# A change to a kernel

A Trainium2 kernel in raw Bass. Each change is traced through the code before it is run; then its result is given, and at the end why.

## The inputs

From the reference program:

~~~python
kernel_name = 'mk_recurrent_d1_jaxref_r8_3e0b0f'
~~~

The reference program's inputs, by name, type and shape:

~~~text
L0_attn_x: float32 [8, 512, 128]
L0_attn_Wq: float32 [128, 128]
L0_attn_Wk: float32 [128, 128]
L0_attn_Wv: float32 [128, 128]
L0_attn_Wo: float32 [128, 128]
L0_attn_compressibility: float32 [16, 1, 1]
L0_attn_phase_threshold: float32 [16, 1, 1]
L0_ffn_norm1_w: float32 [128]
L0_ffn_norm2_w: float32 [128]
L0_ffn_wq: float32 [128, 128]
L0_ffn_wk: float32 [128, 128]
L0_ffn_wv: float32 [128, 128]
L0_ffn_wo: float32 [128, 128]
L0_ffn_router_w: float32 [128, 8]
L0_ffn_sh_gate: float32 [128, 256]
L0_ffn_sh_up: float32 [128, 256]
L0_ffn_sh_down: float32 [256, 128]
L0_ffn_e_gate: float32 [8, 128, 256]
L0_ffn_e_up: float32 [8, 128, 256]
L0_ffn_e_down: float32 [8, 256, 128]
~~~

## The kernel

This version passes the check below. Parts that the changes do not touch are left out, as marked.

~~~python
import concourse.bass as bass
from concourse import mybir
from contextlib import ExitStack
B, L, D = 8, 512, 128
H, HD = 16, 8
E, F = 8, 256
NE = E + 1
NT = L // 128
NG = H // 4
VW = 12
NFH = F // 128
PAIRS = [(0, 2), (0, 0), (0, 1), (1, 0), (1, 1), (2, 0)]
COPIES = {"Q": (slice(0, 3), slice(3, 5), slice(5, 6)), "K": (slice(1, 6, 2), slice(2, 5, 2), slice(0, 1))}
HP = H // 2
HALF = 64
ROW_ADD = HD * len(PAIRS)
RUNS = {"X": (0, 2), "W": (2, 4), "Y": (4, 6), "Z": (6, 8)}
PADDED = 4
MASKED = -10000.0
NEVER = -1e30
STAGE1 = [(g, "all", [j]) for g in range(NG) for j in range(NT)]
STAGE2 = [(g, kind, js) for g in range(NG) for kind, js in (("first", [0]), ("second", [1]), ("rest", [3, 2]))]
ATTENTION = STAGE1 + STAGE2
N1, UNITS = len(STAGE1), len(ATTENTION)
SLOTS = 4
def width(n):
    _g, kind, js = ATTENTION[n]
    return L if kind == "all" else sum(L - 128 * j for j in js)
# ... lines 29 to 38 stand in the diff
spread(MAX["Z"], {5: 3, 6: 4, 7: 4, 8: 5})
PLACES[3].insert(2, "outT")
PLACES[5].insert(2, "maxT_Y")
PLACES[9] += ["maxT_Z"]
PLACES[16] += ["hT", "xnT"]
PLACES[17] += ["Q2"]
PLACES[18] += ["K2"]
PLACES[19] += ["V2", ("oT2", 0)]
PLACES[20] += [("oT2", 1), ("oT2", 2)]
PLACES[21] += [("oT2", 3)]
PLACES[22] += ["ctxT2"]
PLACES[23] += ["proj2"]
PLACES[25] += ["Q1"]
PLACES[26] += ["h2T"]
PLACES[27] += ["logits", "K1"]
PLACES[EXPERT] += ["suffix"]
PLACES[EXPERT + 1] += [("oT1", 0), "combT", ("oT1", 1)]
PLACES[EXPERT + 3] += [("oT1", 2), ("oT1", 3)]
spread(MAX["X"], {EXPERT + e: n for e, n in enumerate((0, 0, 5, 4, 4, 3))})
spread(MAX["W"], {EXPERT + 5 + e: n for e, n in enumerate((2, 6, 6, 2))})
PLACES[EXPERT + 4].insert(2, "V1")
PLACES[EXPERT + 4].insert(4, "ctxT1")
# ... lines 61 to 84 stand in the diff
        self.total = [(len(self.order) + 1) // 2, len(self.order) // 2]
        self.before = before
    def __call__(self, name):
        n = self.at[name]
        return n % 2, self.before[n % 2] + n // 2
    def row(self, it):
        later = Uses.__new__(Uses)
# ... lines 92 to 99 stand in the diff
O_USES = (2 * NG // 2 + 1, 2 * NG // 2)
WEIGHED = 2 * len(STAGE2)
DOWNS = NE + 1
DEPTH = 3
SPLIT_STEPS = 8
STORED = 3 * 2 * 16
def program(nc, x, par, n1w, n2w, w1, w2, router, w_gu, w_dn, out):
    dt, ALU, ACT, AX = mybir.dt, mybir.AluOpType, mybir.ActivationFunctionType, mybir.AxisListType
    fp32, fp32r, bf16 = dt.float32, dt.float32r, dt.bfloat16
    ctx_ = ExitStack()
    with ctx_:
        def sb(name, shape, t=fp32):
            return ctx_.enter_context(nc.sbuf_tensor(name, shape, t))
        def sem(name):
            return ctx_.enter_context(nc.semaphore(name))
# ... lines 115 to 156 left out
        count = {run: 2 * (p1 - p0) * NT for run, (p0, p1) in RUNS.items()}
        mh = {run: sb("mh" + run, [128, 2, n], bf16) for run, n in count.items()}
        mT = {run: sb("mT" + run, [2 * n, 128], bf16) for run, n in count.items()}
# ... lines 160 to 198 left out
        S = [pb("S0", 1024), pb("S1", 1024)]
# ... lines 200 to 202 left out
        m_full, m_read = [sem("m_full0"), sem("m_full1")], [sem("m_read0"), sem("m_read1")]
# ... lines 204 to 214 left out
        max_ready = {run: sem("max_ready" + run) for run in RUNS}
# ... lines 216 to 218 left out
        row_in = {run: sem("row_in" + run) for run in RUNS}
# ... lines 220 to 237 left out
        def read(u, name):
            k, n = u(name)
            return m_read[k], n + 2
# ... lines 241 to 243 left out
        def wait_apart(engine, semaphore, value):
            engine.wait_ge(semaphore, value)
            engine.sem_inc(passed, 1)
# ... lines 247 to 250 left out
        def store_part(engine, name, i, part):
            at = COPIES[name[0]][part]
            copies = len(range(*at.indices(len(PAIRS))))
            for r in range(2):
                engine.dma_start(scratch[name][r, at].rearrange("c p n -> p c n"),
                                 parts[i % 2][HALF * r:HALF * r + HALF, part:part + 1, :].broadcast_to([HALF, copies, L]))\
                    .then_inc(stored[name], 16)
        def load_stack(engine, name, bt):
            engine.wait_ge(stored[name], (bt + 1) * STORED)
            if name == "K2" and (not isinstance(bt, int) or bt > 0):
# ... lines 261 to 267 left out
        def _(sp):
            sp.dma_start(xin[:, :, :], x_t[0]).then_inc(xin_in, 16)
            sp.dma_start(pars[:, :, :], par).then_inc(par_in, 16)
            sp.dma_start(n1s[:, :], n1w).then_inc(n_in, 16)
            sp.dma_start(n2s[:, :], n2w).then_inc(n_in, 16)
            sp.dma_start(rts[:, :], router).then_inc(w_in, 16)
            def restack(name, i, bt):
                sp.wait_ge(parts_ready, bt * 4 + i + 1)
                for part in range(3):
                    store_part(sp, name, i, part)
                load_stack(sp, name, bt)
            def maxima_rows(run):
                per, (p0, p1) = count[run] // 2, RUNS[run]
                for part in range(2):
                    for r in range(2):
                        at, i = HALF * r + ROW_ADD + part, 2 * part + r
                        sp.dma_start(stack["Q2"][at:at + 1, p0:p1, :].rearrange("o h (t n) -> o (h t) n", n=128),
                                     mT[run][i * per:(i + 1) * per, :]).then_inc(row_in[run], 16)
            def prepare(u, bt, it=None):
                if it is None:
                    for i, name in enumerate(("Q2", "K2")):
                        for part, (ready, value) in enumerate((read(u, name), (second_part, i + 1), (parts_ready, i + 1))):
                            wait_apart(sp, ready, value)
                            store_part(sp, name, i, part)
                    for name in ("Q2", "K2"):
                        load_stack(sp, name, bt)
                else:
                    for k in range(2):
                        wait_apart(sp, s_full[k], it * S_USES + N1)
                    restack("Q2", 0, bt)
                    restack("K2", 1, bt)
                    for k in range(2):
                        wait_apart(sp, s_full[k], it * S_USES + UNITS)
# ... lines 301 to 307 stand in the diff
                    for i, name in ((2, "Q1"), (3, "K1")):
                        sp.wait_ge(parts_ready, i + 1)
                        for part in range(3):
                            store_part(sp, name, i, part)
            def spread_weights(u, it):
                wait_apart(sp, *read(u, "combT"))
                sp.dma_start(weights_of, cT[:, :]).then_inc(cb_stored, 16)
                wait_apart(sp, cb_stored, it * 16 + 16)
                for e in range(E):
                    sp.dma_start(CB[:, e, :], weights_of[e:e + 1, :].broadcast_to([128, L])).then_inc(cb_full[e], 16)
            def store(u, it, name):
                wait_apart(sp, *read(u, name))
                sp.dma_start(out_t[bass.ds(it, 1)].rearrange("o p t d -> (o p) t d"), xres[:, :, :]).then_inc(written, 16)
                wait_apart(sp, written, it * 16 + 16)
            def row(u, it, following):
                if following:
                    wait_apart(sp, xn_ready, it + 1)
                    sp.dma_start(xin[:, :, :], x_t[bass.ds(it + 1, 1)].rearrange("o p t d -> (o p) t d")).then_inc(xin_in, 16)
# ... lines 326 to 334 stand in the diff
                if it == 0:
                    sp.wait_ge(setup, 2)
                    for name in ("Q1", "K1"):
                        load_stack(sp, name, 0)
                if following:
                    prepare(u, it + 1, it)
                else:
                    spread_weights(u, it)
                    store(u, it, "outL")
            sp.wait_ge(kset, 4)
            prepare(FIRST, 0)
            for it in range(B):
                row(ROWS[it], it, it < B - 1)
        @block.gpsimd
        def _(pool):
            g = nc.gpsimd
# ... lines 351 to 368 left out
            def split_steps(u, name, bt, following):
                i = ("Q2", "K2", "Q1", "K1").index(name)
                s, p, c = split[i % 2], parts[i % 2], bt * SPLIT_STEPS + 2 * i - 4
                wait_apart(pool, *read(u, name))
# ... lines 373 to 380 left out
            def weigh_expert(it, e):
                k, c = score_use(it, 2 * (EXPERT + e) + 1)
# ... lines 383 to 387 left out
            def row(u, it, following):
# ... lines 389 to 391 left out
                wait_apart(pool, *read(ROWS[it - 1] if it else FIRST, "V1"))
                if it > 0:
                    wait_apart(pool, *full(ROWS[it - 1] if it else FIRST, "suffix"))
# ... lines 395 to 397 left out
                for n in range(N1, UNITS):
                    if following and n == 18:
                        steps = split_steps(u, "Q2", it + 1, True)
                    if following and n == 21:
                        steps = split_steps(u, "K2", it + 1, True)
                    if following and 18 <= n < 24:
                        next(steps)
                for e in range(1, NE - 1):
                    if following and e < 3:
# ... lines 407 to 414 left out
            for name in ("Q1", "K1"):
                for _step in split_steps(FIRST, name, 0, False):
# ... lines 417 to 420 left out
        def _(act):
# ... lines 422 to 432 left out
            def evacuate(u, name, dst, **scale):
                k, _n = u(name)
                act.wait_ge(*full(u, name))
                a.activation(dst, M[k][0:dst.shape[0], 0:dst.shape[-1]], ACT.Identity, **scale).then_inc(m_read[k], 1)
# ... lines 437 to 441 left out
            def projection(u, name, bt):
                i = ("Q2", "K2", "Q1", "K1").index(name)
                k, _n = u(name)
                scale = {"Q2": {"scale": HD ** -0.5}, "Q1": {"scale": qs1[:, :]}}.get(name, {})
                if i >= 2:
                    act.wait_ge(stored[("Q2", "K2")[i - 2]], (bt + 1) * STORED)
                elif not isinstance(bt, int) or bt > 0:
                    act.wait_ge(stored[("Q1", "K1")[i]], bt * STORED)
# ... lines 450 to 452 left out
            def take(u, name, bt):
                if name[:5] == "maxT_":
                    evacuate(u, name, mT[name[5]][:, :])
                elif name == "xnT":
                    evacuate(u, name, xnT[:, :])
                elif name == "hT":
                    evacuate(u, name, hT[:, :], scale=n1s[:, :])
                elif name == "h2T":
                    k, _n = u(name)
                    act.wait_ge(*full(u, name))
                    a.activation(h2T[:, :], M[k][:, :], ACT.Identity, scale=n2s[:, :])
                    a.activation(h2hi[:, :], M[k][:, :], ACT.Identity, scale=n2s[:, :]).then_inc(m_read[k], 1)
                elif name in ("ctxT2", "ctxT1"):
                    evacuate(u, name, ctxT[:, :])
                elif name == "proj1":
                    evacuate(u, name, sT[:, :], scale=0.5)
                elif name in ("V2", "V1"):
                    copy_v(u, name, V2 if name == "V2" else V1)
                elif name in ("Q2", "K2", "Q1", "K1"):
                    projection(u, name, bt)
            def acc_out(it, G):
                k, _c = acc_use(it, G)
                last = NT * G + NT - 1 if G < NG else N1 + 3 * (G - NG) + 2
                act.wait_ge(pv_done, it * UNITS + last + 1 + SLOTS)
                a.activation(OS[:, G % NG, :], O[k][:, :], ACT.Copy).then_inc(o_read[k], 1)
            def weights(it, n, q):
# ... lines 479 to 486 left out
                a.activation(PT[:, n % SLOTS, 2 * q * w:2 * q * w + 2 * w].rearrange("p (r n) -> p r n", r=2),
                             S[k][:, :].rearrange("p (r n) -> p r n", r=2)[:, :, 0:w],
                             ACT.Exp if n < N1 else ACT.Sigmoid).then_inc(s_read[k], 1)
            def row(u, it, following):
                bt = it + 1
                outs = {**{NT * G + NT + (2 if G < NG - 1 else 1): G for G in range(NG)}, **{N1 + 3 * g + 6: NG + g for g in range(NG - 2)},
                        UNITS - 1: 2 * NG - 2}
                for n in range(2, UNITS):
                    names = u.places[n]
                    weights(it, n, 0)
                    for name in names[:len(names) // 2]:
                        take(u, name, bt)
                    weights(it, n, 1)
                    if n == N1 + 6:
# ... lines 501 to 503 left out
                    for name in names[len(names) // 2:]:
                        take(u, name, bt)
                    if n == 24:
                        act.wait_ge(*read(u, "proj2"))
                        for t in range(NT):
                            a.activation(h2t[:, t, :], x1[:, t, :], ACT.Square, accum_out=ssum[:, t:t + 1]).then_inc(squared, 1)
                act.wait_ge(*read(u, "logits"))
                a.activation(lp[:, :, :], ld[:, :, :], ACT.Sigmoid).then_inc(exps_ready, 1)
                a.activation(lq[:, :, :], ld[:, :, :], ACT.Sigmoid, scale=-1.0).then_inc(exps_ready, 1)
                for e in range(NE):
                    k, c = score_use(it, 2 * (EXPERT + e))
# ... lines 515 to 521 left out
                    for name in u.places[EXPERT + e]:
                        take(u, name, bt)
# ... lines 524 to 526 left out
                if following:
                    a.activation(warm[:, :], n1s[:, :], ACT.Exp)
                    for q in range(2):
                        weights(it + 1, 0, q)
                    take(u, "maxT_W", bt)
                    for q in range(2):
                        weights(it + 1, 1, q)
                act.wait_ge(out_scaled, it + 1)
                a.activation(gT[:, :], O[0][:, :], ACT.Tanh, scale=0.5).then_inc(o_read[0], 1)
            tau()
            act.wait_ge(n_in, 32)
            for n in FIRST.places:
                for name in FIRST.places[n]:
                    if name == "Q1":
                        act.wait_ge(tau_step, 5)
                        a.activation(pt[7][:, 0:H], pt[6][:, 0:H], ACT.Sigmoid).then_inc(tau_step, 1)
# ... lines 543 to 549 stand in the diff
                        act.wait_ge(gu_in, 32)
                        for i in range(2):
                            a.activation(wgu_hi[:, :, i * F:i * F + F], gu_raw[i], ACT.Copy).then_inc(gu_hi, 1)
# ... lines 553 to 558 stand in the diff
        def _(dve):
            v = nc.vector
            steps = [0]
            def step(ins, apart=False):
                ins.then_inc(dve_step, 1)
                steps[0] += 1
                if apart:
                    wait_apart(dve, dve_step, steps[0])
                else:
                    dve.wait_ge(dve_step, steps[0])
            def norm_stats(bt):
                dve.wait_ge(xin_in, bt * 16 + 16)
                for t in range(NT):
                    last = v.bn_stats(stats[:, t, :], xin[:, t, :])
                step(last, apart=True)
# ... lines 574 to 578 left out
                inverse_root(rinv[:, 0:2, :], root[:, 0:2, :], newton[:, :, :])
            def inverse_root(y, x, t):
                step(v.tensor_scalar(y.bitcast(dt.int32), x.bitcast(dt.int32), 1, None, ALU.logical_shift_right))
                step(v.tensor_scalar(y.bitcast(dt.int32), y.bitcast(dt.int32), -1.0, 1597463007.0, ALU.mult, ALU.add))
                for _i in range(3):
                    step(v.tensor_tensor(t, y, x, ALU.mult))
                    step(v.scalar_tensor_tensor(t, t, -0.5, y, ALU.mult, ALU.mult))
                    step(v.scalar_tensor_tensor(y, t, 1.5, y, ALU.add, ALU.mult))
            def norm_apply(bt):
                for dst, i, ready in ((ht, 1, h_ready), (xn, 0, xn_ready)):
                    for t in range(NT):
                        last = v.tensor_scalar(dst[:, t, :], xin[:, t, :], mv[:, t, 0:1], rinv[:, i, t:t + 1],
                                               ALU.subtract, ALU.mult)
                    last.then_inc(ready, 1)
            def maximum(u, name):
                _m, h, t = name
# ... lines 595 to 602 stand in the diff
                src = nmax[:, :, p0:p1, :].rearrange("p r h t -> p r (h t)")
                hi, lo = (dst[:, part, :].rearrange("p (r n) -> p r n", r=2) for part in range(2))
                step(v.tensor_copy(hi, src))
                v.tensor_tensor(lo, src, hi, ALU.subtract).then_inc(ready, 1)
            def attention_out(u, name, t):
                k, _n = u((name, t))
                w = M[k][:, :].rearrange("p (g q c) -> p (g q) c", g=NG, c=32)
                dve.wait_ge(*full(u, (name, t)))
                if name == "oT1":
                    step(v.tensor_tensor(dsum[:, t, :], w[:, :, HD], dcorr[:, t, :], ALU.add))
                    v.tensor_tensor(corr[:, t, :].rearrange("p (h d) -> p h d", h=H), w[:, :, 0:HD],
                                    corr[:, t, :].rearrange("p (h d) -> p h d", h=H), ALU.add).then_inc(m_read[k], 1)
                    step(v.reciprocal(rden[:, t, :], dsum[:, t, :]))
                    dve.wait_ge(*read(u, (name, t)))
                    v.tensor_tensor(ctxs[:, t, :].rearrange("p (h d) -> p h d", h=H),
# ... lines 618 to 629 left out
            def router(u, it):
# ... lines 631 to 633 left out
                step(v.tensor_reduce(lsum[:, :], lp[:, :, :], AX.X, ALU.add))
# ... lines 635 to 639 left out
                v.tensor_tensor(dtop[:, :], top[:, :, 0], top[:, :, 1], ALU.subtract).then_inc(gap_ready, 1)
                for t in range(NT):
                    last = v.max_index(topi[:, t, :], top[:, t, :], lp[:, t, :])
                step(last)
                step(v.tensor_copy(topf[:, :, :], topi[:, :, :]))
            def combine(it):
                dve.wait_ge(top_ready, it + 1)
                for i, half in ((0, 0.5), (1, -0.5)):
                    last = v.tensor_scalar(wtop[:, i, :], wgap[:, :], half, 0.5, ALU.mult, ALU.add)
                step(last)
                shape = [128, NT, E]
                for i, dst in ((0, lp), (1, lq)):
                    step(v.tensor_tensor(dst[:, :, :], iota_f[:, :].unsqueeze(1).broadcast_to(shape),
                                         topf[:, :, i:i + 1].broadcast_to(shape), ALU.is_equal))
                    step(v.tensor_tensor(dst[:, :, :], dst[:, :, :], wtop[:, i, :].unsqueeze(2).broadcast_to(shape), ALU.mult))
# ... lines 655 to 661 stand in the diff
                        dve.wait_ge(*read(u, "suffix"))
                    attention_out(u, *name)
                elif name == "proj2":
                    dve.wait_ge(*full(u, name))
                    dve.wait_ge(carried, it + 1)
                    v.tensor_tensor(x1[:, :, :].rearrange("p t d -> p (t d)"), M[k][:, :],
                                    x1[:, :, :].rearrange("p t d -> p (t d)"), ALU.add).then_inc(m_read[k], 1)
                elif name == "logits":
                    dve.wait_ge(*full(u, name))
                    lg = M[k][:, 0:NT * E].rearrange("p (t e) -> p t e", t=NT)
                    step(v.tensor_reduce(lmax[:, :], lg, AX.X, ALU.max))
                    v.tensor_tensor(ld[:, :, :], lg, lmax[:, :].unsqueeze(2).broadcast_to([128, NT, E]),
                                    ALU.subtract).then_inc(m_read[k], 1)
                    router(u, it)
                elif name == "suffix":
                    dve.wait_ge(*full(u, name))
                    v.tensor_tensor(corr[:, :, :].rearrange("p t (h d) -> p t h d", h=H),
                                    M[k][:, :].rearrange("p (t h d) -> p t h d", t=NT, h=H),
                                    cneg[:, :].unsqueeze(1).unsqueeze(3).broadcast_to([128, NT, H, HD]),
                                    ALU.mult).then_inc(m_read[k], 1)
                elif name in ("outT", "outL"):
                    dve.wait_ge(*full(u, name))
                    dve.wait_ge(xres_in, it * 16)
                    v.tensor_tensor(xres[:, :, :].rearrange("p t d -> p (t d)"), M[k][:, :],
                                    xres[:, :, :].rearrange("p t d -> p (t d)"), ALU.add).then_inc(m_read[k], 1)
                elif name == "combT":
                    dve.wait_ge(*full(u, name))
                    v.tensor_copy(cT[:, :], M[k][0:E, :]).then_inc(m_read[k], 1)
            def out_by_s(it):
                dve.wait_ge(down_done, (it + 1) * DOWNS + DEPTH)
                dve.wait_ge(*read(ROWS[it], "proj1"))
# ... lines 693 to 696 left out
            last_of = {run: max(n for n, names in PLACES.items() if MAX[run][-1] in names) for run in ("X", "W")}
# ... lines 698 to 701 left out
                step(v.tensor_tensor(bsplit[:, 2, :], pt[5][:, 0:H], bsplit[:, 1, :], ALU.subtract))
                step(v.tensor_tensor(bparts[:, :, :], bparts[:, :, :], bsplit[:, :, :], ALU.mult))
                step(v.tensor_reduce(brow[:, :], bparts[:, :, :].rearrange("p a (h r) -> p h a r", r=2), AX.XY, ALU.add))
                step(v.tensor_scalar(never[:, :], below[:, :], NEVER, None, ALU.mult))
                v.tensor_copy(stack["Q1"][:, :, :], brow[:, :].unsqueeze(2).broadcast_to([128, HP, L])).then_inc(setup, 1)
                dve.wait_ge(counted, 2)
                v.tensor_copy(iota_f[:, :], iota_i[:, :])
                step(v.tensor_copy(rest_f[:, :], rest_i[:, :]))
                dve.wait_ge(tau_step, 6)
                step(v.scalar_tensor_tensor(cneg[:, :], pt[7][:, 0:H], 1.0, pt[7][:, 0:H], ALU.subtract, ALU.mult))
                step(v.tensor_tensor(dcorr[:, :, :], rest_f[:, :].unsqueeze(2).broadcast_to([128, NT, H]),
                                     cneg[:, :].unsqueeze(1).broadcast_to([128, NT, H]), ALU.mult))
                step(v.tensor_scalar(dcorr[:, :, :], dcorr[:, :, :], -2.5e-7, None, ALU.add))
            def row(u, it, following):
                bt = it + 1
# ... lines 717 to 724 stand in the diff
                        out_by_s(it - 1)
                    if n == 1 and it > 0:
# ... lines 727 to 733 stand in the diff
                    norm_apply(bt)
                for n in range(N1, UNITS):
                    weigh(it, n, 0)
                    for name in u.places[n]:
                        if name != "logits":
                            take(u, it, name)
                    if n == 24:
                        dve.wait_ge(squared, (it + 1) * NT)
                        step(v.tensor_scalar(root[:, 2, :], ssum[:, :], 1.0 / D, 1e-6, ALU.mult, ALU.add))
                        inverse_root(rinv[:, 2, :], root[:, 2, :], newton[:, 0, :])
                        for t in range(NT):
                            last = v.tensor_scalar(h2t[:, t, :], x1[:, t, :], rinv[:, 2, t:t + 1], None, ALU.mult)
                        last.then_inc(h2_ready, 1)
                    if n == 26:
                        dve.wait_ge(*read(u, "h2T"))
                        v.tensor_tensor(h2lo[:, :], h2T[:, :], h2hi[:, :], ALU.subtract).then_inc(h2r_ready, 1)
                    weigh(it, n, 1)
                take(u, it, "logits")
                for e in range(NE):
                    work = u.places[EXPERT + e]
                    early = len(work) * 4 // 6 if e > 1 else 2
                    if e > 0:
                        for name in work[:early]:
                            take(u, it, name)
                    k, c = score_use(it, 2 * (EXPERT + e))
                    k2, c2 = score_use(it, 2 * (EXPERT + e) + 1)
                    dve.wait_ge(s_read[k], c + 2)
                    dve.wait_ge(s_full[k2], c2 + 1)
                    v.tensor_tensor(AB[e % DEPTH], AB[e % DEPTH], S[k2][:, :], ALU.mult).then_inc(s_read[k2], 1)
                    if e == 0:
                        take(u, it, "suffix")
                        combine(it)
                    if e > 0:
                        for name in work[early:]:
# ... lines 768 to 774 stand in the diff
                                AB[(NE - 1) % DEPTH].rearrange("p (f n) -> p f n", f=NFH),
                                CB[:, E - 1, :].unsqueeze(1).broadcast_to([128, NFH, L]), ALU.mult).then_inc(routed_last, 1)
                if not following:
                    out_by_s(it)
                    out_gated(it)
                    take(u, it + 1, "outL")
            for k in range(2):
                dve.sem_inc(m_read[k], 1)
                dve.sem_inc(s_read[k], 1)
            norm_stats(0)
            norm_apply(0)
            dve.wait_ge(tau_step, 2)
            v.tensor_scalar(pt[2][:, :], pt[1][:, :], 1.0, None, ALU.add).then_inc(tau_step, 1)
            v.memset(V2[:, :, :, :], 0.0)
            step(v.memset(V1[:, :, :, :], 0.0))
            v.memset(V2[:, :, :, HD:HD + 1], 1.0)
            v.memset(V1[:, :, :, HD:HD + 1], 1.0).then_inc(setup, 1)
            for i, name in enumerate(("Q2", "K2")):
                s, p = split[i], parts[i]
                dve.wait_ge(*read(FIRST, name))
# ... lines 795 to 799 left out
            step(v.tensor_scalar(pt[4][:, :], pt[2][:, :], -1.0, None, ALU.add))
            step(v.tensor_scalar(pt[5][:, :], pt[4][:, :], 0.0, None, ALU.is_equal))
            step(v.tensor_tensor(pt[6][:, :], pt[4][:, :], pt[5][:, :], ALU.add))
            step(v.reciprocal(pt[6][:, :], pt[6][:, :]))
            step(v.tensor_tensor(pt[6][:, :], pt[6][:, :], pt[3][:, :], ALU.mult))
            step(v.tensor_tensor(pt[6][:, :], pt[6][:, :], pt[5][:, :], ALU.add))
            step(v.tensor_tensor(pt[6][:, :], pt[6][:, :], pt[1][:, :], ALU.mult))
            step(v.scalar_tensor_tensor(pt[6][:, :], pars[:, 0, :], 0.0, pt[6][:, :], ALU.max, ALU.add))
            step(v.tensor_scalar(pt[6][:, :], pt[6][:, :], 1e-6, None, ALU.add))
            step(v.reciprocal(pt[5][:, :], pt[6][:, :]))
            step(v.tensor_scalar(pt[3][:, :], pt[5][:, :], 2.0, None, ALU.mult))
            v.tensor_scalar(qs1[:, :], pt[3][:, H:H + 1], HD ** -0.5, None, ALU.mult).then_inc(scaled, 1)
            step(v.scalar_tensor_tensor(pt[4][:, :], pars[:, 1, :], -1.0, pt[3][:, :], ALU.mult, ALU.mult))
            v.scalar_tensor_tensor(pt[6][:, :], pt[3][:, :], MASKED, pt[4][:, :], ALU.mult, ALU.add).then_inc(tau_step, 1)
            for k in range(2):
                v.memset(O[k][:, :], 0.0).then_inc(o_read[k], 1)
# ... lines 816 to 826 stand in the diff
        def _(pe):
            t_ = nc.tensor
            order, current = [], [None]
            def begin(u, name):
                if u is not current[0]:
                    assert current[0] is None or order == current[0].order
                    order.clear()
                    current[0] = u
                order.append(name)
                assert u.order[len(order) - 1] == name, (name, u.order[len(order) - 1])
                k, _n = u(name)
                pe.wait_ge(*free(u, name))
                return k
            def transposed(u, name, src):
                k = begin(u, name)
                for t in range(NT):
# ... lines 843 to 852 left out
            def maximum(u, name):
                k = begin(u, name)
                _m, h, t = name
                a, hp = HALF * (h % 2), h // 2
                if u is not FIRST and (name in MAX["X"] or name in MAX["W"]):
                    t_.matmul(M[k][:, :], stack["Q2"][:, hp, t * 128:t * 128 + 128], KX[:, h % 2, hp, :],
                              start=True, stop=True).then_inc(m_full[k], 1)
                    return
                t_.matmul(M[k][:, :], stack["Q2"][a:a + ROW_ADD, hp, t * 128:t * 128 + 128], stack["K2"][a:a + ROW_ADD, hp, :],
                          start=True, stop=True).then_inc(m_full[k], 1)
            def maxima_T(u, name, src, ready, n):
                pe.wait_ge(ready, n + 1)
                k = begin(u, name)
                t_.matmul(M[k][0:src.shape[1] * src.shape[2], 0:128], src[:, :, :], identb[:, :], start=True, stop=True)\
                    .then_inc(m_full[k], 1)
# ... lines 868 to 872 left out
            def scores(it, n, q):
# ... lines 874 to 876 left out
                key, query = ("K2", "Q2") if n < N1 else ("K1", "Q1")
                hp, at = 2 * g + q, 0
                if n >= N1:
# ... lines 880 to 883 left out
                for j in js:
                    i0 = 0 if n < N1 else 128 * j
                    for r in range(2):
                        rows = slice(HALF * r, HALF * r + HALF)
                        last = t_.matmul(S[k][:, 512 * r + at:512 * r + at + L - i0],
                                         stack[key][rows, hp, 128 * j:128 * j + 128],
                                         stack[query][rows, hp, i0:L], start=n < N1, stop=True, skip_group_check=n >= N1)
                    at += L - i0
                last.then_inc(s_full[k], 1)
            def with_v(it, n, half=None):
                g, _kind, js = ATTENTION[n]
                G, V, w = (g, V2, width(n)) if n < N1 else (NG + g, V1, width(n))
# ... lines 896 to 898 left out
                if n >= N1:
                    pe.wait_ge(weighed, it * WEIGHED + 2 * (n - N1) + 2)
# ... lines 901 to 903 left out
                at = 0
                for j in js:
                    i0, i1 = (128 * j if n >= N1 else 0, L) if half is None else (half * L // 2, (half + 1) * L // 2)
                    if n < N1:
                        at = i0
                    for q in range(4):
                        last = t_.matmul(O[k][32 * q:32 * q + VW, i0:i1], V[:, j, 4 * g + q, :],
                                         PT[:, n % SLOTS, w * q + at:w * q + at + i1 - i0],
                                         start=(j == 0), stop=(NT - 1 in js and j == js[-1] and half != 0))
                    at += i1 - i0
                if half != 0:
                    last.then_inc(pv_done, 1)
            def second_product(it, e):
                if e == 0:
                    pe.wait_ge(o_read[0], it * O_USES[0] + NG + 1)
                    k, c = score_use(it, 2 * EXPERT + 1)
# ... lines 920 to 929 left out
            def expert(it, e):
                for i in range(2):
                    k, c = score_use(it, 2 * (EXPERT + e) + i)
                    pe.wait_ge(s_read[k], c + 1)
                    for f in range(NFH):
                        cols = slice(i * F + f * 128, i * F + f * 128 + 128)
                        dst = S[k][:, f * 512:f * 512 + 512]
                        t_.matmul(dst, wgu_hi[:, e, cols], h2hi[:, :], start=True, stop=False)
                        t_.matmul(dst, wgu_hi[:, e, cols], h2lo[:, :], start=False, stop=False)
                        last = t_.matmul(dst, wgu_lo[:, e, cols], h2hi[:, :], start=False, stop=True)
                        if f == NFH - 1:
                            last.then_inc(s_full[k], 1)
                        yield
                if e >= 2:
                    yield from second_product(it, e - 2)
            def wait_read(u, earlier, name):
                if u(earlier)[0] != u(name)[0]:
# ... lines 947 to 954 stand in the diff
                        else:
                            pe.wait_ge(stacked_KX, bt * 32)
# ... lines 957 to 963 stand in the diff
                elif name == "hT":
                    pe.wait_ge(h_ready, bt + 1)
                    transposed(u, name, ht)
                elif name in ("Q2", "K2", "Q1", "K1"):
                    if name == "Q2":
                        if u is FIRST:
                            pe.wait_ge(w_in, 48)
                        wait_read(u, "hT", name)
                    if name == "Q1":
                        wait_read(u, "xnT", name)
                    w, src = (w2s, hT) if name[1] == "2" else (w1s, xnT)
                    projected(u, name, w[:, 0 if name[0] == "Q" else 1, :], src)
                elif name in ("V2", "V1"):
                    projected_v(u, name, (w2s if name == "V2" else w1s)[:, 2, :], hT if name == "V2" else xnT)
                elif name[0] in ("oT2", "oT1"):
# ... lines 979 to 1026 left out
            def first_scores(it):
                pe.wait_ge(stacked["K2"], (it + 1) * 32)
                pe.wait_ge(row_in["X"], (it + 1) * 64)
                for q in range(2):
                    scores(it, 0, q)
            def row(u, it, following):
                v_at = {n: n - 2 for n in range(2, N1 + 2)} | {n: n - 3 for n in range(N1 + 3, UNITS)}
                for name in u.places[1]:
                    work(u, it, name)
                for n in range(2, UNITS):
                    if n == N1 - 1:
                        pe.wait_ge(setup, 2)
                    for run, (p0, _p1) in RUNS.items():
                        if n == NT * (p0 // 2) and n:
                            pe.wait_ge(row_in[run], (it + 1) * 64)
                    if n == N1:
                        for name in ("Q1", "K1"):
                            pe.wait_ge(stacked[name], (it + 1) * 32)
                    names = u.places[n]
                    for i in range(4):
                        if i % 2 == 0:
                            scores(it, n, i // 2)
                        elif v_at.get(n, N1) < N1 and v_at[n] % NT > 0:
# ... lines 1050 to 1052 left out
                        for name in names[len(names) * i // 4:len(names) * (i + 1) // 4]:
                            work(u, it, name)
                with_v(it, UNITS - 3)
                pe.wait_ge(h2r_ready, it + 1)
                for e in range(NE):
                    names = u.places[EXPERT + e]
                    steps = 6 if e >= 2 else 4
                    for i, _step in enumerate(expert(it, e)):
                        if e == 0 and i < 2:
                            with_v(it, UNITS - 2 + i)
                        for name in names[len(names) * i // steps:len(names) * (i + 1) // steps]:
                            work(u, it, name)
                if following:
                    first_scores(it + 1)
                for _step in second_product(it, NE - 2):
                    pass
                if following:
                    work(u, it, "maxT_W")
                    for q in range(2):
                        scores(it + 1, 1, q)
                    for name in ROWS[it + 1].places[0]:
                        work(ROWS[it + 1], it + 1, name)
                for t in range(NT):
                    last = t_.matmul(O[0][:, t * 128:t * 128 + 128], x1[:, t, :], ident[:, :], start=False, stop=False)
                last.then_inc(down_done, 1)
                for _step in second_product(it, NE - 1):
                    pass
                if not following:
                    work(u, it, "outL")
                    assert order == u.order
# ... lines 1083 to 1092 stand in the diff
                work(ROWS[0], 0, name)
            for it in range(B):
                row(ROWS[it], it, it < B - 1)
_INS = ["x", "par", "n1w", "n2w", "w1", "w2", "router", "w_gu", "w_dn"]
def kernel(L0_attn_x, L0_attn_Wq, L0_attn_Wk, L0_attn_Wv, L0_attn_Wo, L0_attn_compressibility, L0_attn_phase_threshold,
           L0_ffn_norm1_w, L0_ffn_norm2_w, L0_ffn_wq, L0_ffn_wk, L0_ffn_wv, L0_ffn_wo, L0_ffn_router_w,
           L0_ffn_sh_gate, L0_ffn_sh_up, L0_ffn_sh_down, L0_ffn_e_gate, L0_ffn_e_up, L0_ffn_e_down):
    import numpy as np
    import concourse.bacc as bacc
    from concourse import mybir as mb
    from concourse.bass_utils import run_bass_kernel_spmd
    def per_head(v):
        v = np.asarray(v).reshape(H)
        return np.concatenate([np.broadcast_to(v, (128, H)), np.repeat(v, HD)[channels, None]], axis=1)
    channels = np.arange(D).reshape(HP, 2, HD).transpose(1, 2, 0).reshape(D)
# ... lines 1108 to 1130 left out
~~~

## The check

Each version is built for the chip and then run in the instruction-level simulator with its race detector on. The run must end, and the outputs must be finite and agree with the reference within bounds. A version can fail by a data race, a semaphore race, a deadlock, NaN or inf, wrong values, a read of memory that it has not written, or a refusal by the build. The simulator fills memory that was never written with NaN and refuses most reads of bytes that still belong to an earlier tile.

## Change 1, to the kernel above

~~~diff
--- before.py
+++ after.py
@@ -29,10 +29,10 @@
 MAX = {run: [("max", 2 * hp + r, t) for hp in range(*pairs) for t in range(NT) for r in range(2)] for run, pairs in RUNS.items()}
 EXPERT, END = UNITS, UNITS + NE
 PLACES = {n: [] for n in range(END + 1)}
-def spread(work, counts, places=PLACES):
+def spread(work, counts):
     at = 0
     for n, count in counts.items():
-        places[n] += work[at:at + count]
+        PLACES[n] += work[at:at + count]
         at += count
     assert at == len(work)
 spread(MAX["Y"], {0: 1, 1: 3, 2: 4, 3: 4, 4: 4})
@@ -61,24 +61,15 @@
 PLACES[EXPERT + 5].insert(2, "proj1")
 PLACES[EXPERT + 6].insert(2, "maxT_X")
 PLACES[END] += ["maxT_W", "outL"]
-CLOSING, OPENING = MAX["W"][:8], [("own", h, t) for _m, h, t in MAX["W"][8:]]
-LATE = {"maxT_W", *MAX["W"][8:]}
 START = PLACES | {16: ["hT"], 18: ["K2", "xnT"], UNITS - 1: PLACES[UNITS - 1] + ["V1"],
                   EXPERT + 4: [w for w in PLACES[EXPERT + 4] if w != "V1"],
                   EXPERT + 5: [w for w in PLACES[EXPERT + 5] if w not in MAX["W"]],
-                  EXPERT + 6: CLOSING[:1] + ["maxT_X"] + CLOSING[1:], EXPERT + 7: [], EXPERT + 8: []}
-OPEN = PLACES | {n: [] for n in range(N1)}
-spread(OPENING, {0: 2, 1: 3, 2: 3}, OPEN)
-spread(MAX["Y"], {2: 2, 3: 4, 4: 5, 5: 5}, OPEN)
-spread(MAX["Z"], {6: 4, 7: 4, 8: 4, 9: 4}, OPEN)
-OPEN[3].insert(1, "maxT_W0")
-OPEN[6].insert(2, "maxT_Y")
-OPEN[10] += ["maxT_Z"]
+                  EXPERT + 6: MAX["W"][:1] + ["maxT_X"] + MAX["W"][1:], EXPERT + 7: [], EXPERT + 8: []}
 AHEAD = {"xnT", "hT", "Q2", "K2", "V2", "Q1", "K1", "V1", "maxT_X", *MAX["X"], "maxT_W", *MAX["W"]}
 class Uses:
-    def __init__(self, own, following, before=(0, 0), behind=True, places=PLACES, without=()):
+    def __init__(self, own, following, before=(0, 0), behind=True, places=PLACES):
         here = {"outT": own and behind, "outL": own and not following}
-        self.places = {n: [w for w in work if w not in without and here.get(w, following if w in AHEAD else own)]
+        self.places = {n: [w for w in work if here.get(w, following if w in AHEAD else own)]
                        for n, work in places.items()}
         self.order = [w for n in sorted(self.places) for w in self.places[n]]
         self.at = {name: n for n, name in enumerate(self.order)}
@@ -92,8 +83,8 @@
         later.places, later.order, later.at, later.total = self.places, self.order, self.at, self.total
         later.before = tuple(b + it * t for b, t in zip(self.before, self.total))
         return later
-FIRST = Uses(False, True, without=LATE, places=START)
-ROW0 = Uses(True, True, FIRST.total, behind=False, places=OPEN)
+FIRST = Uses(False, True, places=START)
+ROW0 = Uses(True, True, FIRST.total, behind=False)
 LOOP = Uses(True, True, tuple(f + r for f, r in zip(FIRST.total, ROW0.total)))
 ROWS = [ROW0] + [LOOP.row(it - 1) for it in range(1, B - 1)] + [Uses(True, False, LOOP.row(B - 2).before)]
 S_USES = UNITS + NE
@@ -301,7 +292,7 @@
                     spread_weights(u, it)
                     restack("Q1", 2, bt)
                     restack("K1", 3, bt)
-                for run in ("X",) if it is None else ("X", "W"):
+                for run in ("X", "W"):
                     wait_apart(sp, *read(u, "maxT_" + run))
                     maxima_rows(run)
                 if it is None:
@@ -326,9 +317,6 @@
                 if it > 0:
                     store(u, it - 1, "outT")
                 sp.dma_start(xres[:, :, :], x_t[bass.ds(it, 1)].rearrange("o p t d -> (o p) t d")).then_inc(xres_in, 16)
-                if it == 0:
-                    wait_apart(sp, *read(u, "maxT_W0"))
-                    maxima_rows("W")
                 for run in ("Y", "Z"):
                     wait_apart(sp, *read(u, "maxT_" + run))
                     maxima_rows(run)
@@ -543,7 +531,8 @@
                         act.wait_ge(scaled, 1)
                     if name == "V2":
                         act.wait_ge(setup, 1)
-                    take(FIRST, name, 0)
+                    if name != "maxT_W":
+                        take(FIRST, name, 0)
                     if name == "V2":
                         act.wait_ge(tau_step, 3)
                         a.activation(pt[3][:, :], pt[2][:, :], ACT.Ln).then_inc(tau_step, 1)
@@ -553,6 +542,8 @@
             for n in range(2):
                 for q in range(2):
                     weights(0, n, q)
+                if n == 0:
+                    take(FIRST, "maxT_W", 0)
             for it in range(B):
                 row(ROWS[it], it, it < B - 1)
         @block.vector
@@ -595,8 +586,8 @@
                 k, _n = u(name)
                 dve.wait_ge(*full(u, name))
                 v.tensor_reduce(nmax[:, h % 2, h // 2, t:t + 1], M[k][:, :], AX.X, ALU.max, negate=True).then_inc(m_read[k], 1)
-            def maxima_parts(u, run, blocks):
-                dst, ready = mh[run], max_ready[run]
+            def maxima_parts(u, run):
+                blocks, dst, ready = MAX[run], mh[run], max_ready[run]
                 for b in blocks[-2:]:
                     dve.wait_ge(*read(u, b))
                 p0, p1 = RUNS[run]
@@ -655,7 +646,7 @@
                 v.tensor_tensor(comb[:, :, :], lp[:, :, :], lq[:, :, :], ALU.add).then_inc(comb_ready, 1)
             def take(u, it, name):
                 k, _n = u(name)
-                if name[0] in ("max", "own"):
+                if name[0] == "max":
                     maximum(u, name)
                 elif name[0] in ("oT1", "oT2"):
                     if name == ("oT1", 0):
@@ -717,8 +708,6 @@
                 for n in range(N1):
                     for name in u.places[n]:
                         take(u, it, name)
-                    if OPENING[-1] in u.places[n]:
-                        maxima_parts(u, "W", OPENING)
                     if it == 0 and n == 10:
                         constants()
                     if n == 0 and it > 0:
@@ -727,7 +716,7 @@
                         out_gated(it - 1)
                     for run in ("Y", "Z"):
                         if MAX[run][-1] in u.places[n]:
-                            maxima_parts(u, run, MAX[run])
+                            maxima_parts(u, run)
                 if following:
                     norm_stats(bt)
                     dve.wait_ge(carried, it + 1)
@@ -768,7 +757,7 @@
                             take(u, it, name)
                     for run in last_of:
                         if following and EXPERT + e == last_of[run]:
-                            maxima_parts(u, run, MAX[run])
+                            maxima_parts(u, run)
                 dve.wait_ge(s_read[1], it * S_USES + S_USES + 1)
                 dve.wait_ge(cb_full[E - 1], it * 16 + 16)
                 v.tensor_tensor(AB[(NE - 1) % DEPTH].rearrange("p (f n) -> p f n", f=NFH),
@@ -816,11 +805,10 @@
             dve.wait_ge(shaped, 4)
             step(v.tensor_copy(identb[:, :], ident[:, :]))
             dve.sem_inc(down_done, DEPTH)
-            for name in MAX["X"]:
-                maximum(FIRST, name)
-            maxima_parts(FIRST, "X", MAX["X"])
-            for name in CLOSING:
-                maximum(FIRST, name)
+            for run in ("X", "W"):
+                for name in MAX[run]:
+                    maximum(FIRST, name)
+                maxima_parts(FIRST, run)
             for it in range(B):
                 row(ROWS[it], it, it < B - 1)
         @block.tensor
@@ -947,8 +935,8 @@
                     pe.wait_ge(*read(u, earlier))
             def work(u, it, name):
                 bt = it + 1
-                if name[0] in ("max", "own"):
-                    if name == MAX["X"][0] and name[0] == "max":
+                if name[0] == "max":
+                    if name == MAX["X"][0]:
                         pe.wait_ge(stacked["Q2"], (bt + 1) * 32)
                         if u is FIRST:
                             pe.wait_ge(stacked["K2"], 32)
@@ -957,7 +945,7 @@
                     maximum(u, name)
                 elif name[:5] == "maxT_":
                     run = name[5]
-                    maxima_T(u, name, mh[run], max_ready[run], bt if run in ("X", "W") and name[6:] != "0" else it)
+                    maxima_T(u, name, mh[run], max_ready[run], bt if run in ("X", "W") else it)
                 elif name == "xnT":
                     pe.wait_ge(xn_ready, bt + 1)
                     transposed(u, name, xn)
@@ -1083,10 +1071,12 @@
             pe.wait_ge(shaped, 4)
             for n in FIRST.places:
                 for name in FIRST.places[n]:
-                    work(FIRST, -1, name)
+                    if name != "maxT_W":
+                        work(FIRST, -1, name)
             pe.wait_ge(dn_in, 16)
             pe.wait_ge(pv_done, SLOTS)
             first_scores(0)
+            work(FIRST, -1, "maxT_W")
             for q in range(2):
                 scores(0, 1, q)
             for name in ROWS[0].places[0]:
~~~

### Trace

1. Hunks in order.
   - `spread`: loses its `places` argument and writes `PLACES`.
   - `START`: `CLOSING`, `OPENING`, `LATE` and `OPEN` go; `START[EXPERT+6]` takes all 16 W blocks.
   - `Uses`: loses `without`; `FIRST` and `ROW0` are built without it, so the counts on M[0]/M[1] change.
   - SP `prepare`: always does runs X and W (`mT["W"]`, `stack["Q2"]`, `row_in["W"]`).
   - SP `row`: loses the it == 0 W rows.
   - ACT: skips maxT_W in the FIRST loop and takes it after `weights(0, 0, q)`.
   - DVE: `maxima_parts` takes `MAX[run]`; "own" goes; the opening reduces X, then W.
   - PE: "own" and the "0" suffix go; maxT_W is issued after `first_scores(0)`.

2. Names first. `CLOSING`, `OPENING`, `LATE`, `OPEN` and `maxT_W0` appear in no printed line afterwards. Both `maxima_parts` callers in `row` pass `(u, run)`, and so does the opening. The remaining `spread` calls use two arguments. Nothing dangles in the printed code.

3. Use order of `FIRST` (UNITS = 28 = EXPERT, N1 = 16). hT, Q2, K2, xnT, V2, Q1, K1, V1 are indices 0 to 7. The X blocks in EXPERT+2 to +5 number 5+4+4+3 = 16, indices 8 to 23. `START[EXPERT+6]` gives W[0] = 24, maxT_X = 25, W[1..15] = 26 to 40. END gives maxT_W = 41; outL is filtered because `own` is False. The total is 42, split (21, 21). EXPERT+5 drops its two W blocks, and +7 and +8 are empty, so each W block occurs once.

4. Does PE meet the assertion in `begin`? Its loop skips only maxT_W. `first_scores(0)` uses S and never calls `begin`. Then `work(FIRST, -1, "maxT_W")` appends index 41, which is `u.order[41]`. The next call comes from `ROWS[0].places[0]`, where `order == current[0].order` holds with 42 names. The START dict keeps PLACES' ascending keys, so loop order equals sorted order.

5. M semaphore values. `read` gives `m_read[k] >= n + 2`, and DVE adds one to each at the start. maxT_W is k = 1, n = 20, so its read is awaited at 22: one initial, twenty earlier reads, then ACT's own. ROW0's first name has k = 0, n = 21, and slot 0 reaches 1 + 21 = 22 once W[15] is read. The body of `free` is not printed, but its counts come from the same `Uses`.

6. Could ACT and DVE increments on one `m_read` swap? maxT_X is on slot 1, and W[2] (index 27) is the next use there. PE's `pe.wait_ge(*free(u, name))` holds W[2] until ACT has evacuated maxT_X. DVE meanwhile reads W[1] on slot 0. For maxT_W the previous slot-1 use is W[14], index 39, and PE waits for it; the later slot-1 use is in ROW0 and waits for ACT. Each increment therefore has one possible place.

7. `maxima_parts(FIRST, "W")` reads nmax that 16 reductions wrote. The Trainium skill's page on VectorE says the drain does not make a same-engine read-after-write safe. Here `for b in blocks[-2:]` waits for W[14] on slot 1 and W[15] on slot 0. Those counts contain every earlier read on both slots, so all 16 writes are complete. After `step(...)` orders hi, the lo subtraction carries `then_inc(ready, 1)`.

8. `max_ready["W"]`: the opening makes it 1. PE's maxT_W in FIRST has it = -1, bt = 0, and waits for 1. Row 0's `last_of["W"]` is EXPERT+8 and makes it 2; PE's maxT_W there has bt = 1 and waits for 2. A middle row, it = 3, waits for 5 and finds 1 + 4. Row 6 is the last that follows: it waits for 8 and gets 8. Y and Z keep `it`, with one increment per row. Row 0 now also uses PLACES for these: Y is 1+3+4+4+4 = 16 blocks with maxT_Y at n = 5, after the parts at n = 4; maxT_Z at 9 follows Z's last block at 8.

9. Is there a cycle in the opening? PE needs `row_in["X"] >= 64`. SP issues the X rows after maxT_X and before its W wait, so these arrive. PE issues scores of unit 0 and then waits `max_ready["W"] >= 1`, which DVE reaches without any W transpose. ACT runs `weights(0, 0, q)` on the already issued scores and then takes maxT_W. PE's `scores(0, 1, q)` needs S freed by `weights(0, 0, q)`, which ACT performs before waiting for maxT_W. SP gets 22 on `m_read[1]`, issues the W rows, then stores Q1 and K1. Could those later stores be needed before? PE asks for stacked Q1/K1 only at n == N1. ACT's FIRST Q1/K1 projections wait for stored Q2/K2, and those stores precede both row runs. The pool's `split_steps` middle is left out, but maxT_W does not wait on the pool's opening `split_steps` in any printed line. No cycle closes.

10. Removed waits: SP lost `wait_apart(sp, *read(u, "maxT_W0"))` together with its DMAs, and gains the maxT_W wait in `prepare`. Four W DMAs add 64. PE waits 64 × (it + 1) at n = NT × (2//2) = 4. Row 0 finds its 64 from the opening; row 1 finds 128 from row 0's `prepare`; row 7 asks 512 and gets 8 × 64. The wait demands the full total of the issued DMAs, so partial completions cannot meet it.

11. Do the W DMAs overlap a reader of `stack["Q2"]`? They write partitions 48, 49, 112 and 113, hp 2 and 3. Scores of units 0 to 3 read hp 0 and 1. Unit 4 is behind the wait of step 10. FIRST's W matmuls read partitions a to a+47 only, as do row 0's Y and Z blocks. The full-height matmul applies only to X and W outside FIRST, much later. The regions are disjoint.

12. Reuse of mT and mh. ACT's first write of `mT["W"]` has no earlier user; its [32, 128] destination matches 2 × 16 rows of mh. SP's DMAs read it after `m_read[1] >= 22`. ACT rewrites it at the end of row 0, after scores that PE issued behind `row_in["W"] >= 64`. DVE rewrites `mh["W"]` at row 0's last expert, long after ACT's read of the transpose. Nothing is read before it is written.

13. PSUM and ACT. The maxT_W matmul goes to M[1] while ACT reads S or DVE reads M[0], which are different tensors. The Identity between two Exps is a cheap function that the Trainium skill's ScalarE page puts in every set. The 32-row Identity evacuation from PSUM to SBUF is legal.

14. Row 0 without "own": DVE walks n = 0 to 15 over Y and Z names, calls `constants()` at n = 10, and SP's `setup` wait sits after the Z rows at place 9. ACT starts at n = 2, and places 0 and 1 hold only Y blocks, so it skips nothing of its own. LOOP's `before` comes from the new totals.

15. Weighing: the riskiest new access is SP's W row write into `stack["Q2"]` from `mT["W"]` at the opening. `wait_apart(sp, *read(u, "maxT_W"))` closes its source side, and `pe.wait_ge(row_in[run], (it + 1) * 64)` its reader side. Orders, counts and waits agree on all five engines where printed, so the forecast is that the version passes, the remaining risk lying in omitted lines.

Verdict before the run: it passes the check (chance of passing: 93 in 100).

### Result

The version passed the check. It also gave the right result on a Trainium2 chip.

## Why change 1 passed

A near version failed with a data race:

~~~text
PsumBankConflict: PSUM bank conflict (core 0): DVE READ(M0) and the earlier PE WRITE(M0) both use PSUM bank 6, partitions 0-31, and nothing orders them: the earlier instruction is PE instruction #37 and engine DVE is only synchronized with PE instructions through #36.
Prior Instruction I-6812 :  PE Matmult wait:S[m_read0]>=13 out=[dt.float32@M0_set:[[512, 128], [1, 512]]] in=[dt.bfloat16@stackK2_set+1024:[[4096, 48], [1, 512]], dt.bfloat16@stackQ2_set+1024:[[4096, 48], [1, 128]]] start_tensor_calc=True stop_tensor_calc=True tile_size=(64, 128) tile_position=(0, 0)  update:S[m_full0]++1
[cut]
~~~

From that version to this one:

~~~diff
--- before.py
+++ after.py
@@ -532,5 +532,6 @@
                     if name == "V2":
                         act.wait_ge(setup, 1)
-                    take(FIRST, name, 0)
+                    if name != "maxT_W":
+                        take(FIRST, name, 0)
                     if name == "V2":
                         act.wait_ge(tau_step, 3)
@@ -542,4 +543,6 @@
                 for q in range(2):
                     weights(0, n, q)
+                if n == 0:
+                    take(FIRST, "maxT_W", 0)
             for it in range(B):
                 row(ROWS[it], it, it < B - 1)
@@ -803,6 +806,4 @@
             step(v.tensor_copy(identb[:, :], ident[:, :]))
             dve.sem_inc(down_done, DEPTH)
-            for name in MAX["X"]:
-                maximum(FIRST, name)
             for run in ("X", "W"):
                 for name in MAX[run]:
@@ -1071,8 +1072,10 @@
             for n in FIRST.places:
                 for name in FIRST.places[n]:
-                    work(FIRST, -1, name)
+                    if name != "maxT_W":
+                        work(FIRST, -1, name)
             pe.wait_ge(dn_in, 16)
             pe.wait_ge(pv_done, SLOTS)
             first_scores(0)
+            work(FIRST, -1, "maxT_W")
             for q in range(2):
                 scores(0, 1, q)
~~~

The easiest break is the opening's use of M[0] and M[1]. Each matmul product must be reduced once, because every reduction adds 1 to `m_read[k]` and PE takes the next turn on that count. In this version `for run in ("X", "W"):` with `for name in MAX[run]:` reduces each of the 32 blocks once.

The near version kept `for name in MAX["X"]: maximum(FIRST, name)` in front of that loop, so the X blocks were reduced twice. After the first pass `dve.wait_ge(*full(u, name))` is already met and orders nothing.

The message fits. PE's `wait:S[m_read0]>=13` is slot-0 use n = 12, index 24, which is W[0]. Its offset 1024 is hp 2 times 512. DVE was synchronized through #36, likely X[15] on M[1], and its read of M0 met #37. The DVE read is likely the repeated X[0].

The second pass would also add 8 extra increments to each `m_read`; their effect is not run. The moved `maxT_W` lines do not explain the message.

The deciding rule comes from the code: one reduction per product. The message reports the unordered accesses. The Trainium skill's PSUM page says two engines on one bank and quadrant at the same time raise `PSUM_COLLISION`.

The trace in hindsight. Steps 3 and 5 decided it: 42 uses, 21 per slot, each with one increment. Recounted, the 22 on `m_read[1]`, the 22 before ROW0's first name, index 24 for W[0], 64 per run and 512 in row 7 all hold. Step 5 assumed one reduction per block, and step 1's "reduces X, then W" touches the loop that guarantees it.

Step 13 is false in "or DVE reads M[0]": maxT_W follows `pe.wait_ge(ready, n + 1)`, and `maxima_parts` signals only after W[15] is read, so no DVE read of M[0] remains then.

Steps 5 and 6 rest on the omitted `free`, and step 9 on the omitted parts of `weights` and the pool. The pass settles those doubts for the simulator, and the chip run gave the right result.

To carry over. When a loop over PSUM products on two alternating buffers is merged or moved, count that each product is consumed once: a repeated consumer's full-wait is already met and its extra read increment can release the buffer early.
